# A change to a kernel

A Trainium2 kernel in raw Bass. Each change is traced through the code before it is run; then its result is given, and at the end why.

## The inputs

The reference program's inputs, by name, type and shape:

~~~text
x: float32 [16, 64, 128, 128]
L0_conv_wq: float32 [128, 128]
L0_conv_bq: float32 [128]
L0_conv_wk: float32 [128, 128]
L0_conv_bk: float32 [128]
L0_conv_wv: float32 [128, 128]
L0_conv_bv: float32 [128]
L0_conv_wo: float32 [128, 128]
L0_conv_bo: float32 [128]
L0_conv_w1: float32 [128, 512]
L0_conv_b1: float32 [512]
L0_conv_w2: float32 [512, 128]
L0_conv_b2: float32 [128]
L0_conv_ln1_g: float32 [128]
L0_conv_ln1_b: float32 [128]
L0_conv_ln2_g: float32 [128]
L0_conv_ln2_b: float32 [128]
~~~

## The kernel

This version passes the check below.

~~~python
import concourse.bass as bass
from concourse import mybir
from contextlib import ExitStack
F32 = mybir.dt.float32
BF16 = mybir.dt.bfloat16
F32R = mybir.dt.float32r
ALU = mybir.AluOpType
ACT = mybir.ActivationFunctionType
AX = mybir.AxisListType
P = 128
H, D = 8, 16
SEQS = 4
T = SEQS * P
FF = 512
FC = FF // P
HU = 4
UNITS = SEQS * H // HU
VW = 32
EPS = 1e-5
HI, MID, LO = range(3)
REST = 1
Q_PARTS = (HI, HI, HI, MID, MID, LO)
K_PARTS = (HI, MID, LO, HI, MID, HI)
PROD = len(Q_PARTS) * D
STACK_DMAS = 2 * len(Q_PARTS)
MAXROWS = 3
UNROLL = 48
LEAD = 8
DMA = 16
def build(nc, x, wq, bq, wk, bk, wv, bv, wo, bo, w1, b1, w2, b2, g1, be1, g2, be2, out):
    n_seq = x.shape[0] * x.shape[1]
    G = n_seq // SEQS
    LAST = LEAD + (G - LEAD) // UNROLL * UNROLL
    assert UNROLL % 4 == 0 and LEAD < LAST < G
    x_g = x.rearrange("b r k m -> (b r) k m").rearrange("(g s) k m -> g k s m", s=SEQS)
    out_g = out.rearrange("b r k m -> (b r) k m").rearrange("(g s) k m -> g k s m", s=SEQS)
    with ExitStack() as ctx:
        def sb(name, shape, dt=F32):
            return ctx.enter_context(nc.sbuf_tensor(name, shape, dt))
        def sem(name):
            return ctx.enter_context(nc.semaphore(name))
        wq_in, wk_in = sb("wq_in", [P, H, D]), sb("wk_in", [P, H, D])
        wq_parts, wk_parts = sb("wq_parts", [P, 2, P], F32R), sb("wk_parts", [P, 2, P], F32R)
        wv_sb, wo_sb = sb("wv_sb", [P, P]), sb("wo_sb", [P, P])
        w1_sb, w2_sb = sb("w1_sb", [P, FF]), sb("w2_sb", [P, FC, P])
        w1g_sb, w1_parts = sb("w1g_sb", [P, FF]), sb("w1_parts", [P, 2, FF], F32R)
        bq_col, bk_col, bv_col, g1_col, be1_col = (sb(n, [P, 1]) for n in ("bq_col", "bk_col", "bv_col", "g1_col", "be1_col"))
        b1_col = sb("b1_col", [P, FC])
        bo_row, b2_row = sb("bo_row", [P, SEQS, P]), sb("b2_row", [P, SEQS, P])
        be1_row, g1_row = sb("be1_row", [P, SEQS, P]), sb("g1_row", [P, SEQS, P])
        g2_row, be2_row = sb("g2_row", [P, SEQS, P]), sb("be2_row", [P, SEQS, P])
        bv_wide, ident = sb("bv_wide", [P, P]), sb("ident", [P, P])
        minus_half, minus_one, eps_sb = (sb(n, [P, SEQS]) for n in ("minus_half", "minus_one", "eps_sb"))
        pause = sb("pause", [P, 1])
        x_sb = sb("x_sb", [P, 2, SEQS, P])
        xb_sb = sb("xb_sb", [P, 4, SEQS, P])
        xT_sb, xT_parts = sb("xT_sb", [P, 2, T]), sb("xT_parts", [P, 2, T], F32R)
        parts = sb("parts", [P, 2, 6, T], BF16)
        rest_sb = sb("rest_sb", [P, 2, T])
        stack = sb("stack", [PROD + MAXROWS, 4, 2, H, T], BF16)
        v_ones = sb("v_ones", [P, 4, SEQS, H, VW])
        max_sb = sb("max_sb", [P, 2, H, SEQS])
        max_parts = sb("max_parts", [H * SEQS, MAXROWS, P], BF16)
        prob_sb = sb("prob_sb", [P, 4, HU * P])
        ob_sb = sb("ob_sb", [P, 2, HU * P])
        recip = sb("recip", [P, 2, 4 * HU])
        o_sb = sb("o_sb", [P, T])
        onT_sb = sb("onT_sb", [P, T])
        z_sb, n_sb, x1_sb = sb("z_sb", [P, SEQS, P]), sb("n_sb", [P, SEQS, P]), sb("x1_sb", [P, SEQS, P])
        x1g_sb = sb("x1g_sb", [P, SEQS, P])
        nT_parts = sb("nT_parts", [P, 2, T], F32R)
        h_sb = sb("h_sb", [P, FC, T])
        y_sb, m_sb, mg_sb = sb("y_sb", [P, SEQS, P]), sb("m_sb", [P, SEQS, P]), sb("mg_sb", [P, SEQS, P])
        out_sb = sb("out_sb", [P, 2, SEQS, P])
        st1, mv1, ve1, rs1, minus_m1, shift1 = sb("st1", [P, SEQS, 6]), sb("mv1", [P, SEQS, 2]), sb("ve1", [P, SEQS]), *(sb(n, [P, SEQS]) for n in ("rs1", "minus_m1", "shift1"))
        st2, mv2, ve2, rs2, minus_m2, shift2 = sb("st2", [P, SEQS, 6]), sb("mv2", [P, SEQS, 2]), sb("ve2", [P, SEQS]), *(sb(n, [P, SEQS]) for n in ("rs2", "minus_m2", "shift2"))
        s_ps = [ctx.enter_context(nc.psum_tensor(f"s_ps{b}", [P, T], F32)) for b in range(2)]
        sT_ps = [ctx.enter_context(nc.psum_tensor(f"sT_ps{b}", [P, T], F32)) for b in range(2)]
        oT_ps, A, B, C = (ctx.enter_context(nc.psum_tensor(n, [P, T], F32)) for n in ("oT_ps", "bankA", "bankB", "bankC"))
        qk_loaded, qk_made, consts_loaded = sem("qk_loaded"), sem("qk_made"), sem("consts_loaded")
        ident_zero, ident_set, consts_set = sem("ident_zero"), sem("ident_set"), sem("consts_set")
        stack_ones_set = sem("stack_ones_set")
        bv_wide_set, w_products_done, consts_made = sem("bv_wide_set"), sem("w_products_done"), sem("consts_made")
        w1g_set, w_hi_set = sem("w1g_set"), sem("w_hi_set")
        x_loaded = [sem("x_loaded0"), sem("x_loaded1")]
        stack_loaded = [sem("stack_loaded0"), sem("stack_loaded1")]
        max_rows_loaded = sem("max_rows_loaded")
        out_stored = [sem("out_stored0"), sem("out_stored1")]
        xT_done, q_done, k_done, v_done = sem("xT_done"), sem("q_done"), sem("k_done"), sem("v_done")
        s_done, maxT_done, sT_done, pv_done = sem("s_done"), sem("maxT_done"), sem("sT_done"), sem("pv_done")
        wo_done = sem("wo_done")
        nT_done, f1_done, f2_done = sem("nT_done"), sem("f1_done"), sem("f2_done")
        xT_hi, hi_split, v_copied, exp_done = sem("xT_hi"), sem("hi_split"), sem("v_copied"), sem("exp_done")
        nT_hi, h_ready = sem("nT_hi"), sem("h_ready")
        oT_turned, onT_made = sem("oT_turned"), sem("onT_made")
        n_done, m_done = sem("n_done"), sem("m_done")
        rest_made, mid_split, max_done, nT_lo, xT_lo = sem("rest_made"), sem("mid_split"), sem("max_done"), sem("nT_lo"), sem("xT_lo")
        max_hi, max_rest_made, max_mid, max_parts_made = sem("max_hi"), sem("max_rest_made"), sem("max_mid"), sem("max_parts_made")
        recip_made, o_normed = sem("recip_made"), sem("o_normed")
        z_done, st1_done, mv1_done = sem("z_done"), sem("st1_done"), sem("mv1_done")
        y_done, st2_done, mv2_done = sem("y_done"), sem("st2_done"), sem("mv2_done")
        xb_done, lo_split, ve1_done, rs1_done = sem("xb_done"), sem("lo_split"), sem("ve1_done"), sem("rs1_done")
        x1g_done, x1_done, ve2_done, rs2_done = sem("x1g_done"), sem("x1_done"), sem("ve2_done"), sem("rs2_done")
        shift1_done, shift2_done = sem("shift1_done"), sem("shift2_done")
        xT_joined, mg_done, out_ready = sem("xT_joined"), sem("mg_done"), sem("out_ready")
        def live(t, r, lag):
            return not isinstance(t, int) or 0 <= r - lag < G
        def upto(t, r, lag, per=1, plus=0):
            plus += per * (r - lag)
            if isinstance(t, int):
                return min(plus, per * G) if plus > 0 else None
            return t * per + plus if plus else t * per
        def upto_dma(t, r, lag, before=0, per=DMA):
            plus = per * ((r - lag) // 2 + 1 - before)
            if isinstance(t, int):
                return plus if plus > 0 else None
            return t * (per // 2) + plus if plus else t * (per // 2)
        def sT_unit(u):
            return (4, u + 4) if u < 4 else (3, u - 4)
        def iterate(eng, step, begin, first, last, lags):
            for r in range(begin, first):
                step(0, r)
            with eng.Fori(first, last - UNROLL + 1, UNROLL) as t:
                for r in range(UNROLL):
                    step(t, r)
            for r in range(last, G + lags):
                step(0, r)
        N_QK, N_CONST, N_SET, N_MADE = 4, 12 + 2 * H, 4, 4
        block = ctx.enter_context(nc.Block())
        @block.sync
        def _(sp):
            def row(v):
                return v.rearrange("(a b m) -> a b m", a=1, b=1).broadcast_to([P, SEQS, P])
            def col(v):
                return v.rearrange("(p a) -> p a", a=1)
            def by_feature(v):
                return v.rearrange("(h d a) -> d h a", h=H, a=1)
            sp.dma_start(x_sb[:, 0], x_g[0]).then_inc(x_loaded[0], DMA)
            for dst, src in ((wq_in[:].rearrange("p h d -> p (h d)"), wq), (wk_in[:].rearrange("p h d -> p (h d)"), wk),
                             (bq_col[:], by_feature(bq)), (bk_col[:], by_feature(bk))):
                sp.dma_start(dst, src, allow_slow_non_contiguous=True).then_inc(qk_loaded, DMA)
            for dst, src in ((wv_sb[:], wv), (w1_sb[:], w1),
                             (w2_sb[:], w2.rearrange("(c p) m -> p c m", p=P)),
                             (g1_col[:], col(g1)), (be1_col[:], col(be1)),
                             (b1_col[:], b1.rearrange("(c p) -> p c", p=P)),
                             (bo_row[:], row(bo)), (b2_row[:], row(b2)), (be1_row[:], row(be1)),
                             (g1_row[:], row(g1)), (g2_row[:], row(g2)), (be2_row[:], row(be2))):
                sp.dma_start(dst, src, allow_slow_non_contiguous=True).then_inc(consts_loaded, DMA)
            for h in range(H):
                at = (h % HU) * VW + (h // HU) * D
                sp.dma_start(wo_sb[at:at + D], wo[h * D:(h + 1) * D]).then_inc(consts_loaded, DMA)
                sp.dma_start(bv_col[at:at + D], col(bv[h * D:(h + 1) * D]),
                             allow_slow_non_contiguous=True).then_inc(consts_loaded, DMA)
            def step(t, r):
                if live(t, r, 3):
                    sp.wait_ge(max_parts_made, upto(t, r, 3, plus=1))
                    for part in range(MAXROWS):
                        sp.dma_start(stack[PROD + part:PROD + part + 1, (r - 3) % 4, 0],
                                     max_parts[:, part]).then_inc(max_rows_loaded, DMA)
                if live(t, r, -1):
                    if (v := upto(t, r, 0)) is not None:
                        sp.wait_ge(xT_done, v)
                    if (v := upto(t, r, 0)) is not None:
                        sp.wait_ge(xb_done, v)
                    sp.dma_start(x_sb[:, (r + 1) % 2], x_g[t + (r + 1)]).then_inc(x_loaded[(r + 1) % 2], DMA)
                if live(t, r, 7):
                    sp.wait_ge(out_ready, upto(t, r, 7, plus=1))
                    sp.dma_start(out_g[t + (r - 7)], out_sb[:, (r - 7) % 2]).then_inc(out_stored[(r - 7) % 2], DMA)
                if live(t, r, 0):
                    sp.wait_ge(lo_split, upto(t, r, 0, per=2, plus=2))
                    for j in range(len(Q_PARTS)):
                        for c, part in enumerate((Q_PARTS[j], K_PARTS[j])):
                            sp.dma_start(stack[j * D:(j + 1) * D, r % 4, c].rearrange("d h x -> d (h x)"),
                                         parts[:, r % 2, 3 * c + part]).then_inc(stack_loaded[r % 2], DMA)
            iterate(sp, step, 0, LEAD, LAST, 7)
            sp.wait_ge(out_stored[(G - 2) % 2], upto_dma(0, G - 2, 0))
            sp.wait_ge(out_stored[(G - 1) % 2], upto_dma(0, G - 1, 0))
        @block.gpsimd
        def _(pool):
            pool.memset(ident[:], 0.0).then_inc(ident_zero, 1)
            pool.wait_ge(ident_zero, 1)
            pool.affine_select(out=ident[:], in_=ident[:], compare_op=ALU.not_equal, fill=1.0, base=0,
                               pattern=[[-1, P]], channel_multiplier=1).then_inc(ident_set, 1)
            pool.memset(v_ones[:], 1.0).then_inc(consts_set, 1)
            pool.memset(minus_half[:], -0.5).then_inc(consts_set, 1)
            pool.memset(minus_one[:], -1.0).then_inc(consts_set, 1)
            pool.memset(eps_sb[:], EPS).then_inc(consts_set, 1)
            pool.wait_ge(consts_set, N_SET)
            pool.memset(stack[PROD:PROD + MAXROWS, 0:2, 1], 1.0).then_inc(stack_ones_set, 1)
            def lo_part(t, r, c):
                pool.wait_ge(mid_split, upto(t, r, 0, per=2, plus=c + 1))
                if (v := upto_dma(t, r, 0, before=1, per=STACK_DMAS * DMA)) is not None:
                    pool.wait_ge(stack_loaded[r % 2], v)
                pool.tensor_tensor(parts[:, r % 2, 3 * c + LO], rest_sb[:, c], parts[:, r % 2, 3 * c + MID],
                                   ALU.subtract).then_inc(lo_split, 1)
            def normalise(t, r, half):
                pool.wait_ge(recip_made, upto(t, r, 4, per=2, plus=half + 1))
                if (v := upto(t, r, 4)) is not None:
                    pool.wait_ge(onT_made, v)
                pool.tensor_tensor(o_sb[:, 2 * half * P:2 * (half + 1) * P].rearrange("p (c d) -> p c d", d=D),
                                   ob_sb[:, half].rearrange("p (c w) -> p c w", w=VW)[:, :, 0:D],
                                   recip[:, half].unsqueeze(2).broadcast_to([P, 4 * HU, D]), ALU.mult).then_inc(o_normed, 1)
            def step(t, r):
                if live(t, r, 1):
                    pool.wait_ge(x_loaded[(r - 1) % 2], upto_dma(t, r, 1))
                    if (v := upto(t, r, 5, plus=1)) is not None:
                        pool.wait_ge(z_done, v)
                    pool.tensor_tensor(xb_sb[:, (r - 1) % 4], x_sb[:, (r - 1) % 2], bo_row[:],
                                       ALU.add).then_inc(xb_done, 1)
                if live(t, r, 4):
                    normalise(t, r, 0)
                if live(t, r, 5):
                    pool.wait_ge(n_done, upto(t, r, 5, plus=1))
                    if (v := upto(t, r, 5)) is not None:
                        pool.wait_ge(x1_done, v)
                    pool.tensor_tensor(x1g_sb[:], n_sb[:], g1_row[:], ALU.mult).then_inc(x1g_done, 1)
                    pool.wait_ge(x1g_done, upto(t, r, 5, plus=1))
                    if (v := upto(t, r, 5, per=2)) is not None:
                        pool.wait_ge(y_done, v)
                    pool.tensor_tensor(x1_sb[:], x1g_sb[:], be1_row[:], ALU.add).then_inc(x1_done, 1)
                if live(t, r, 0):
                    lo_part(t, r, 0)
                if live(t, r, 0):
                    lo_part(t, r, 1)
                if live(t, r, 4):
                    normalise(t, r, 1)
                if live(t, r, 0):
                    pool.wait_ge(xT_lo, upto(t, r, 0, plus=1))
                    if (v := upto(t, r, 1)) is not None:
                        pool.wait_ge(v_done, v)
                    pool.tensor_tensor(xT_sb[:, r % 2], xT_parts[:, HI].bitcast(F32), xT_parts[:, REST].bitcast(F32),
                                       ALU.add).then_inc(xT_joined, 1)
                if live(t, r, 6):
                    pool.wait_ge(mv2_done, upto(t, r, 6, plus=1))
                    if (v := upto(t, r, 6)) is not None:
                        pool.wait_ge(m_done, v)
                    pool.tensor_tensor(minus_m2[:], mv2[:, :, 0], minus_one[:], ALU.mult)
                    pool.tensor_tensor(ve2[:], mv2[:, :, 1], eps_sb[:], ALU.add).then_inc(ve2_done, 1)
                    pool.wait_ge(ve2_done, upto(t, r, 6, plus=1))
                    pool.tensor_tensor(rs2[:], ve2[:], minus_half[:], ALU.pow).then_inc(rs2_done, 1)
                    pool.wait_ge(rs2_done, upto(t, r, 6, plus=1))
                    pool.tensor_tensor(shift2[:], minus_m2[:], rs2[:], ALU.mult).then_inc(shift2_done, 1)
                if live(t, r, 4):
                    pool.wait_ge(mv1_done, upto(t, r, 4, plus=1))
                    if (v := upto(t, r, 4)) is not None:
                        pool.wait_ge(n_done, v)
                    pool.tensor_tensor(minus_m1[:], mv1[:, :, 0], minus_one[:], ALU.mult)
                    pool.tensor_tensor(ve1[:], mv1[:, :, 1], eps_sb[:], ALU.add).then_inc(ve1_done, 1)
                    pool.wait_ge(ve1_done, upto(t, r, 4, plus=1))
                    pool.tensor_tensor(rs1[:], ve1[:], minus_half[:], ALU.pow).then_inc(rs1_done, 1)
                    pool.wait_ge(rs1_done, upto(t, r, 4, plus=1))
                    pool.tensor_tensor(shift1[:], minus_m1[:], rs1[:], ALU.mult).then_inc(shift1_done, 1)
                if live(t, r, 6):
                    pool.wait_ge(m_done, upto(t, r, 6, plus=1))
                    if (v := upto(t, r, 6)) is not None:
                        pool.wait_ge(out_ready, v)
                    pool.tensor_tensor(mg_sb[:], m_sb[:], g2_row[:], ALU.mult).then_inc(mg_done, 1)
                    pool.wait_ge(mg_done, upto(t, r, 6, plus=1))
                    if (v := upto_dma(t, r, 6, before=1)) is not None:
                        pool.wait_ge(out_stored[(r - 6) % 2], v)
                    pool.tensor_tensor(out_sb[:, (r - 6) % 2], mg_sb[:], be2_row[:], ALU.add).then_inc(out_ready, 1)
            pool.wait_ge(stack_ones_set, 1)
            step(0, 0)
            pool.wait_ge(xT_joined, 1)
            pool.memset(stack[PROD:PROD + MAXROWS, 2:4, 1], 1.0).then_inc(stack_ones_set, 1)
            pool.wait_ge(stack_ones_set, 2)
            pool.wait_ge(consts_loaded, N_CONST * DMA)
            pool.wait_ge(consts_made, N_MADE)
            iterate(pool, step, 1, LEAD, LAST, 6)
        @block.scalar
        def _(act):
            act.wait_ge(qk_loaded, N_QK * DMA)
            def hi_part(t, r, c):
                act.wait_ge((q_done, k_done)[c], upto(t, r, 0, plus=1))
                if (v := upto_dma(t, r, 0, before=1, per=STACK_DMAS * DMA)) is not None:
                    act.wait_ge(stack_loaded[r % 2], v)
                act.activation(parts[:, r % 2, 3 * c + HI], (B, A)[c][:], ACT.Identity,
                               bias=(bq_col, bk_col)[c][:]).then_inc(hi_split, 1)
            def relu(t, r, c):
                act.wait_ge(f1_done, upto(t, r, 5, per=FC, plus=c + 1))
                if (v := upto(t, r, 5, per=2)) is not None:
                    act.wait_ge(f2_done, v)
                act.activation(h_sb[:, c], (C, B)[c % 2][:], ACT.Relu, bias=b1_col[:, c:c + 1]).then_inc(h_ready, 1)
            def step(t, r):
                for u in range(UNITS):
                    lag, unit = sT_unit(u)
                    if live(t, r, lag):
                        n = (UNITS * (r - lag) + unit)
                        act.wait_ge(sT_done, upto(t, r, lag, per=UNITS, plus=unit + 1))
                        if (v := upto(t, r, lag, per=UNITS, plus=unit - 3)) is not None:
                            act.wait_ge(pv_done, v)
                        act.activation(prob_sb[:, n % 4], sT_ps[n % 2][:], ACT.Exp,
                                       scale=float(D) ** -0.5).then_inc(exp_done, 1)
                    if u == 0 and live(t, r, 5):
                        act.wait_ge(shift1_done, upto(t, r, 5, plus=1))
                        if (v := upto(t, r, 5)) is not None:
                            act.wait_ge(nT_done, v)
                        if (v := upto(t, r, 5)) is not None:
                            act.wait_ge(x1g_done, v)
                        for s in range(SEQS):
                            ins = act.activation(n_sb[:, s], z_sb[:, s], ACT.Identity, bias=shift1[:, s:s + 1],
                                                 scale=rs1[:, s:s + 1])
                        ins.then_inc(n_done, 1)
                    if u == 7 and live(t, r, 6):
                        act.wait_ge(shift2_done, upto(t, r, 6, plus=1))
                        if (v := upto(t, r, 6)) is not None:
                            act.wait_ge(mg_done, v)
                        for s in range(SEQS):
                            ins = act.activation(m_sb[:, s], y_sb[:, s], ACT.Identity, bias=shift2[:, s:s + 1],
                                                 scale=rs2[:, s:s + 1])
                        ins.then_inc(m_done, 1)
                    if u == 1 and live(t, r, 0):
                        act.wait_ge(xT_done, upto(t, r, 0, plus=1))
                        if (v := upto(t, r, 0)) is not None:
                            act.wait_ge(k_done, v)
                        if (v := upto(t, r, 0)) is not None:
                            act.wait_ge(xT_joined, v)
                        act.activation(xT_parts[:, HI], C[:], ACT.Copy).then_inc(xT_hi, 1)
                    if u == 2 and live(t, r, 1):
                        act.wait_ge(v_done, upto(t, r, 1, plus=1))
                        if (v := upto(t, r, 4, per=UNITS)) is not None:
                            act.wait_ge(pv_done, v)
                        act.activation(v_ones[:, (r - 1) % 4, :, :, 0:D],
                                       A[:].rearrange("p (s h d) -> p s h d", s=SEQS, h=H),
                                       ACT.Copy).then_inc(v_copied, 1)
                    if u == 2 and live(t, r, 5):
                        act.wait_ge(nT_done, upto(t, r, 5, plus=1))
                        if (v := upto(t, r, 5, per=FC)) is not None:
                            act.wait_ge(f1_done, v)
                        act.activation(nT_parts[:, HI], C[:], ACT.Copy).then_inc(nT_hi, 1)
                    if u == 2 and live(t, r, 0):
                        hi_part(t, r, 0)
                    if u == 3 and live(t, r, 0):
                        hi_part(t, r, 1)
                    if u in (3, 4, 5, 6) and live(t, r, 5):
                        relu(t, r, u - 3)
            step(0, 0)
            act.wait_ge(consts_loaded, N_CONST * DMA)
            act.wait_ge(consts_set, N_SET)
            step(0, 1)
            act.wait_ge(consts_made, N_MADE)
            iterate(act, step, 2, LEAD, LAST, 6)
        @block.vector
        def _(dve):
            dve.wait_ge(qk_loaded, N_QK * DMA)
            for k, (w_parts, w_in) in enumerate(((wq_parts, wq_in), (wk_parts, wk_in))):
                w_hi, w_rest = (w_parts[:, part].rearrange("p (d h) -> p h d", h=H) for part in (HI, REST))
                dve.tensor_copy(w_hi, w_in[:]).then_inc(w_hi_set, 1)
                dve.wait_ge(w_hi_set, k + 1)
                dve.tensor_tensor(w_rest, w_in[:], w_hi.bitcast(F32), ALU.subtract).then_inc(qk_made, 1)
            def rest(t, r, c):
                dve.wait_ge(hi_split, upto(t, r, 0, per=2, plus=c + 1))
                if (v := upto(t, r, 0, per=2, plus=c - 1)) is not None:
                    dve.wait_ge(lo_split, v)
                dve.scalar_tensor_tensor(rest_sb[:, c], (B, A)[c][:], (bq_col, bk_col)[c][:],
                                         parts[:, r % 2, 3 * c + HI], ALU.add, ALU.subtract).then_inc(rest_made, 1)
            def mid(t, r, c):
                dve.wait_ge(rest_made, upto(t, r, 0, per=2, plus=c + 1))
                if (v := upto_dma(t, r, 0, before=1, per=STACK_DMAS * DMA)) is not None:
                    dve.wait_ge(stack_loaded[r % 2], v)
                dve.tensor_copy(parts[:, r % 2, 3 * c + MID], rest_sb[:, c]).then_inc(mid_split, 1)
            def turn_out(t, r, half):
                dve.wait_ge(pv_done, upto(t, r, 4, per=UNITS, plus=4 * half + 4))
                if (v := upto(t, r, 4, per=2, plus=half)) is not None:
                    dve.wait_ge(o_normed, v)
                dve.transpose(ob_sb[:, half].rearrange("p (s b f d) -> p s f b d", s=2, b=4, f=2),
                              oT_ps[:].rearrange("p (s f b q) -> p s f b q", s=2, f=2, b=4)).then_inc(oT_turned, 1)
            def invert(t, r, half):
                dve.wait_ge(oT_turned, upto(t, r, 4, per=2, plus=half + 1))
                dve.reciprocal(recip[:, half], ob_sb[:, half].rearrange("p (c w) -> p c w", w=VW)[:, :, D]).then_inc(recip_made, 1)
            def turn_back(t, r):
                dve.wait_ge(o_normed, upto(t, r, 4, per=2, plus=2))
                if (v := upto(t, r, 4)) is not None:
                    dve.wait_ge(wo_done, v)
                dve.transpose(onT_sb[:], o_sb[:]).then_inc(onT_made, 1)
            def add_y(t, r, half):
                k = 2 * half
                dve.wait_ge(f2_done, upto(t, r, 6, per=2, plus=half + 1))
                dve.wait_ge(x1_done, upto(t, r, 6, plus=1))
                if (v := upto(t, r, 6)) is not None:
                    dve.wait_ge(m_done, v)
                if (v := upto(t, r, 6)) is not None:
                    dve.wait_ge(mv2_done, v)
                dve.tensor_tensor(y_sb[:, k:k + 2], (C, B)[half][:, 0:2 * P].rearrange("p (s m) -> p s m", s=2),
                                  x1_sb[:, k:k + 2], ALU.add).then_inc(y_done, 1)
            def statistics(t, r, lag, src, st, mv, st_done, mv_done, mv_used):
                for s in range(SEQS):
                    ins = dve.bn_stats(st[:, s], src[:, s])
                ins.then_inc(st_done, 1)
                dve.wait_ge(st_done, upto(t, r, lag, plus=1))
                if (v := upto(t, r, lag)) is not None:
                    dve.wait_ge(mv_used, v)
                dve.memset(pause[:], 0.0)
                for s in range(SEQS):
                    ins = dve.bn_aggr(mv[:, s], st[:, s])
                ins.then_inc(mv_done, 1)
            def step(t, r):
                for u in range(UNITS):
                    if u in (0, 4) and live(t, r, 4):
                        turn_out(t, r, u // 4)
                    if u == 4 and live(t, r, 0):
                        mid(t, r, 1)
                    if u in (0, 1) and live(t, r, 6):
                        add_y(t, r, u)
                    if u == 3 and live(t, r, 0):
                        rest(t, r, 1)
                    if u == 6 and live(t, r, 4):
                        turn_back(t, r)
                    if u == 7 and live(t, r, 4):
                        dve.wait_ge(wo_done, upto(t, r, 4, plus=1))
                        dve.wait_ge(xb_done, upto(t, r, 4, plus=1))
                        if (v := upto(t, r, 4)) is not None:
                            dve.wait_ge(n_done, v)
                        if (v := upto(t, r, 4)) is not None:
                            dve.wait_ge(mv1_done, v)
                        dve.tensor_tensor(z_sb[:], A[:].rearrange("p (s m) -> p s m", s=SEQS), xb_sb[:, (r - 4) % 4],
                                          ALU.add).then_inc(z_done, 1)
                    if u == 7 and live(t, r, 4):
                        dve.wait_ge(z_done, upto(t, r, 4, plus=1))
                        statistics(t, r, 4, z_sb, st1, mv1, st1_done, mv1_done, n_done)
                    if live(t, r, 2):
                        n = UNITS * (r - 2) + u
                        s, half = u // 2, u % 2
                        dve.wait_ge(s_done, upto(t, r, 2, per=UNITS, plus=u + 1))
                        if (v := upto(t, r, 3)) is not None:
                            dve.wait_ge(maxT_done, v)
                        dve.reduce_max(max_sb[:, (r - 2) % 2, half * HU:(half + 1) * HU, s],
                                       s_ps[n % 2][:].rearrange("p (h k) -> p h k", h=HU), AX.X).then_inc(max_done, 1)
                    if u == 0 and live(t, r, 3):
                        mT, max_rest = A[0:H * SEQS, 0:P], A[0:H * SEQS, P:2 * P]
                        dve.wait_ge(maxT_done, upto(t, r, 3, plus=1))
                        if (v := upto(t, r, 3, per=MAXROWS * DMA)) is not None:
                            dve.wait_ge(max_rows_loaded, v)
                        dve.tensor_scalar(max_parts[:, HI], mT, -1.0, None, ALU.mult).then_inc(max_hi, 1)
                        dve.wait_ge(max_hi, upto(t, r, 3, plus=1))
                        dve.scalar_tensor_tensor(max_rest, mT, -1.0, max_parts[:, HI],
                                                 ALU.mult, ALU.subtract).then_inc(max_rest_made, 1)
                        dve.wait_ge(max_rest_made, upto(t, r, 3, plus=1))
                        dve.tensor_copy(max_parts[:, MID], max_rest).then_inc(max_mid, 1)
                        dve.wait_ge(max_mid, upto(t, r, 3, plus=1))
                        dve.tensor_tensor(max_parts[:, LO], max_rest, max_parts[:, MID],
                                          ALU.subtract).then_inc(max_parts_made, 1)
                    if u in (0, 4) and live(t, r, 4):
                        invert(t, r, u // 4)
                    if u == 1 and live(t, r, 0):
                        dve.wait_ge(xT_hi, upto(t, r, 0, plus=1))
                        if (v := upto(t, r, 0)) is not None:
                            dve.wait_ge(k_done, v)
                        dve.tensor_tensor(xT_parts[:, REST], C[:], xT_parts[:, HI].bitcast(F32),
                                          ALU.subtract).then_inc(xT_lo, 1)
                    if u == 2 and live(t, r, 5):
                        dve.wait_ge(nT_hi, upto(t, r, 5, plus=1))
                        if (v := upto(t, r, 5, per=FC)) is not None:
                            dve.wait_ge(f1_done, v)
                        dve.tensor_tensor(nT_parts[:, REST], C[:], nT_parts[:, HI].bitcast(F32),
                                          ALU.subtract).then_inc(nT_lo, 1)
                    if u == 2 and live(t, r, 0):
                        rest(t, r, 0)
                        mid(t, r, 0)
                    if u == 5 and live(t, r, 6):
                        dve.wait_ge(y_done, upto(t, r, 6, per=2, plus=2))
                        statistics(t, r, 6, y_sb, st2, mv2, st2_done, mv2_done, m_done)
            step(0, 0)
            dve.wait_ge(consts_loaded, N_CONST * DMA)
            dve.wait_ge(consts_set, N_SET)
            dve.wait_ge(ident_set, 1)
            dve.tensor_scalar(w1g_sb[:], w1_sb[:], g1_col[:], None, ALU.mult).then_inc(w1g_set, 1)
            dve.wait_ge(w1g_set, 1)
            dve.tensor_copy(w1_parts[:, HI], w1g_sb[:]).then_inc(w_hi_set, 1)
            dve.wait_ge(w_hi_set, 3)
            dve.tensor_tensor(w1_parts[:, REST], w1g_sb[:], w1_parts[:, HI].bitcast(F32), ALU.subtract).then_inc(consts_made, 1)
            dve.tensor_scalar(bv_wide[:], ident[:], 0.0, bv_col[:], ALU.mult, ALU.add).then_inc(bv_wide_set, 1)
            dve.tensor_tensor(be1_row[:], be1_row[:], b2_row[:], ALU.add).then_inc(consts_made, 1)
            dve.wait_ge(w_products_done, 2)
            dve.tensor_tensor(bo_row[:], s_ps[0][:].rearrange("p (s m) -> p s m", s=SEQS), bo_row[:],
                              ALU.add).then_inc(consts_made, 1)
            dve.tensor_tensor(b1_col[:], s_ps[1][:, 0:FC], b1_col[:], ALU.add).then_inc(consts_made, 1)
            iterate(dve, step, 1, LEAD, LAST, 6)
        @block.tensor
        def _(pe):
            pe.wait_ge(ident_set, 1)
            pe.wait_ge(qk_made, 2)
            def transposes(bank, srcs):
                for k, src in enumerate(srcs):
                    ins = pe.transpose(bank[:, k * P:(k + 1) * P], src, ident[:])
                return ins
            def three_products(bank, w, xs):
                for k, (a, b) in enumerate(((HI, HI), (HI, REST), (REST, HI))):
                    ins = pe.matmul(bank, w[:, a], xs[:, b], start=k == 0, stop=k == 2)
                return ins
            def hidden(t, r, c):
                if c == 0:
                    pe.wait_ge(nT_lo, upto(t, r, 5, plus=1))
                elif c == 1:
                    pe.wait_ge(rest_made, upto(t, r, 0, per=2, plus=1))
                    if not live(t, r, 0) and (v := upto(t, r, 6, per=2, plus=2)) is not None:
                        pe.wait_ge(y_done, v)
                else:
                    pe.wait_ge(h_ready, upto(t, r, 5, per=FC, plus=c - 1))
                three_products((C, B)[c % 2][:], w1_parts[:, :, c * P:(c + 1) * P], nT_parts).then_inc(f1_done, 1)
            def down(t, r, lag, half):
                for s in range(2):
                    tok = slice((2 * half + s) * P, (2 * half + s + 1) * P)
                    for c in range(FC):
                        if s == 0:
                            pe.wait_ge(h_ready, upto(t, r, lag, per=FC, plus=max(c + 1, FC - 1)))
                        ins = pe.matmul((C, B)[half][:, s * P:(s + 1) * P], h_sb[:, c, tok], w2_sb[:, c],
                                        start=c == 0, stop=c == FC - 1)
                ins.then_inc(f2_done, 1)
            def attend(t, r, lag, first, half):
                for unit in range(first, first + 4):
                    n, s = UNITS * (r - lag) + unit, unit // 2
                    pe.wait_ge(exp_done, upto(t, r, lag, per=UNITS, plus=unit + 1))
                    if unit == 0:
                        pe.wait_ge(v_copied, upto(t, r, lag, plus=1))
                    if unit == first:
                        if (v := upto(t, r, lag, per=2, plus=half)) is not None:
                            pe.wait_ge(oT_turned, v)
                    for j in range(HU):
                        h = HU * (unit % 2) + j
                        ins = pe.matmul(oT_ps[j * VW:(j + 1) * VW, (unit % 4) * P:(unit % 4 + 1) * P],
                                        v_ones[:, (r - lag) % 4, s, h], prob_sb[:, n % 4, j * P:(j + 1) * P],
                                        start=True, stop=True)
                    ins.then_inc(pv_done, 1)
            def step(t, r):
                for u in range(UNITS):
                    if live(t, r, 2):
                        n, s = UNITS * (r - 2) + u, u // 2
                        tok = slice(s * P, (s + 1) * P)
                        if u == 0:
                            pe.wait_ge(stack_loaded[(r - 2) % 2], upto_dma(t, r, 2, per=STACK_DMAS * DMA))
                        if (v := upto(t, r, 2, per=UNITS, plus=u - 1)) is not None:
                            pe.wait_ge(max_done, v)
                        for j in range(HU):
                            h = HU * (u % 2) + j
                            ins = pe.matmul(s_ps[n % 2][:, j * P:(j + 1) * P], stack[0:PROD, (r - 2) % 4, 0, h, tok],
                                            stack[0:PROD, (r - 2) % 4, 1, h, tok], start=True, stop=True)
                        ins.then_inc(s_done, 1)
                    lag, unit = sT_unit(u)
                    if live(t, r, lag):
                        n, s = UNITS * (r - lag) + unit, unit // 2
                        tok = slice(s * P, (s + 1) * P)
                        if unit == 0:
                            pe.wait_ge(max_rows_loaded, upto(t, r, lag, per=MAXROWS * DMA, plus=MAXROWS * DMA))
                        if (v := upto(t, r, lag, per=UNITS, plus=unit - 1)) is not None:
                            pe.wait_ge(exp_done, v)
                        for j in range(HU):
                            h = HU * (unit % 2) + j
                            ins = pe.matmul(sT_ps[n % 2][:, j * P:(j + 1) * P], stack[:, (r - lag) % 4, 1, h, tok],
                                            stack[:, (r - lag) % 4, 0, h, tok], start=True, stop=True)
                        ins.then_inc(sT_done, 1)
                    if u == 0:
                        if live(t, r, 3):
                            pe.wait_ge(max_done, upto(t, r, 3, per=UNITS, plus=UNITS))
                            if (v := upto(t, r, 5, plus=1)) is not None:
                                pe.wait_ge(z_done, v)
                            pe.transpose(A[0:H * SEQS, 0:P], max_sb[:, (r - 3) % 2].rearrange("p h s -> p (h s)"),
                                         ident[:]).then_inc(maxT_done, 1)
                        if live(t, r, 6):
                            down(t, r, 6, 1)
                    if u == 1:
                        if live(t, r, 0):
                            pe.wait_ge(x_loaded[r % 2], upto_dma(t, r, 0))
                            if (v := upto(t, r, 6, per=2, plus=1)) is not None:
                                pe.wait_ge(y_done, v)
                            transposes(C, [x_sb[:, r % 2, s] for s in range(SEQS)]).then_inc(xT_done, 1)
                    if u == 2:
                        if live(t, r, 1):
                            pe.wait_ge(xT_joined, upto(t, r, 1, plus=1))
                            if live(t, r, 3):
                                pe.wait_ge(max_parts_made, upto(t, r, 3, plus=1))
                            else:
                                pe.wait_ge(rest_made, upto(t, r, 1, per=2, plus=2))
                            for s in range(SEQS):
                                ins = pe.matmul(A[:, s * P:(s + 1) * P], xT_sb[:, (r - 1) % 2, s * P:(s + 1) * P],
                                                wv_sb[:], start=True, stop=True)
                            ins.then_inc(v_done, 1)
                        if live(t, r, 5):
                            pe.wait_ge(n_done, upto(t, r, 5, plus=1))
                            pe.wait_ge(xT_lo, upto(t, r, 0, plus=1))
                            if not live(t, r, 0) and (v := upto(t, r, 6, per=2, plus=1)) is not None:
                                pe.wait_ge(y_done, v)
                            transposes(C, [n_sb[:, s] for s in range(SEQS)]).then_inc(nT_done, 1)
                        if live(t, r, 0):
                            if (v := upto(t, r, 6, per=2, plus=2)) is not None:
                                pe.wait_ge(y_done, v)
                            elif (v := upto(t, r, 0, per=2)) is not None:
                                pe.wait_ge(rest_made, v)
                            pe.wait_ge(xT_lo, upto(t, r, 0, plus=1))
                            three_products(B[:], wq_parts[:], xT_parts).then_inc(q_done, 1)
                    if u == 3:
                        if live(t, r, 0):
                            if (v := upto(t, r, 1, plus=1)) is not None:
                                pe.wait_ge(v_copied, v)
                            three_products(A[:], wk_parts[:], xT_parts).then_inc(k_done, 1)
                        if live(t, r, 5):
                            hidden(t, r, 0)
                    if u == 4:
                        if live(t, r, 5):
                            hidden(t, r, 1)
                    if u == 5:
                        if live(t, r, 5):
                            hidden(t, r, 2)
                    if u == 6:
                        if live(t, r, 5):
                            hidden(t, r, 3)
                        if live(t, r, 4):
                            pe.wait_ge(onT_made, upto(t, r, 4, plus=1))
                            pe.wait_ge(rest_made, upto(t, r, 0, per=2, plus=2))
                            if not live(t, r, 0):
                                pe.wait_ge(v_copied, upto(t, r, 1, plus=1))
                                if live(t, r, 3):
                                    pe.wait_ge(max_parts_made, upto(t, r, 3, plus=1))
                                elif (v := upto(t, r, 5, plus=1)) is not None:
                                    pe.wait_ge(z_done, v)
                            for s in range(SEQS):
                                ins = pe.matmul(A[:, s * P:(s + 1) * P], onT_sb[:, s * P:(s + 1) * P], wo_sb[:],
                                                start=True, stop=True)
                            ins.then_inc(wo_done, 1)
                    if u == 7 and live(t, r, 5):
                        down(t, r, 5, 0)
                    if u in (3, 7):
                        half = 1 if u == 3 else 0
                        lag, first = sT_unit(u - 3)
                        if live(t, r, lag):
                            attend(t, r, lag, first, half)
            step(0, 0)
            pe.wait_ge(consts_loaded, N_CONST * DMA)
            pe.wait_ge(consts_set, N_SET)
            pe.wait_ge(bv_wide_set, 1)
            for s in range(SEQS):
                ins = pe.matmul(s_ps[0][:, s * P:(s + 1) * P], bv_wide[:], wo_sb[:], start=True, stop=True)
            ins.then_inc(w_products_done, 1)
            for c in range(FC):
                ins = pe.matmul(s_ps[1][:, c:c + 1], w1_sb[:, c * P:(c + 1) * P], be1_col[:], start=True, stop=True)
            ins.then_inc(w_products_done, 1)
            step(0, 1)
            pe.wait_ge(consts_made, N_MADE)
            pe.wait_ge(stack_ones_set, 2)
            iterate(pe, step, 2, LEAD, LAST, 6)
NAMES = ["wq", "bq", "wk", "bk", "wv", "bv", "wo", "bo", "w1", "b1", "w2", "b2", "ln1_g", "ln1_b", "ln2_g", "ln2_b"]
def kernel(**inputs):
    import numpy as _np
    import concourse.bacc as _bacc
    from concourse import mybir as _mybir
    from concourse.bass_utils import run_bass_kernel_spmd as _run
    nc = _bacc.Bacc("TRN2", target_bir_lowering=False, num_devices=1)
    arrays, args = {}, []
    for name in ["x"] + ["L0_conv_" + n for n in NAMES]:
        a = _np.ascontiguousarray(inputs[name])
        arrays[f"in_{name}"] = a
        args.append(nc.dram_tensor(f"in_{name}", a.shape, _mybir.dt.from_np(a.dtype), kind="ExternalInput").ap())
    out = nc.dram_tensor("out", arrays["in_x"].shape, F32, kind="ExternalOutput").ap()
    build(nc, *args, out)
    return _run(nc, [arrays], core_ids=[0]).results[0]["out"]
~~~

## The check

Each version is built for the chip and then run in the instruction-level simulator with its race detector on. The run must end, and the outputs must be finite and agree with the reference within bounds. A version can fail by a data race, a semaphore race, a deadlock, NaN or inf, wrong values, a read of memory that it has not written, or a refusal by the build. The simulator fills memory that was never written with NaN and refuses most reads of bytes that still belong to an earlier tile. The race detector takes semaphore waits and drains, with what follows from them, as order. Queue order serves between TensorE's matmuls and transposes, except in the row-tile case below; on another engine it does not order a compute instruction's write after an earlier compute instruction's read, whatever the distance. It also counts as data races, when nothing orders them, two engines on one PSUM bank and 32-partition quadrant, reads included; two matmuls from different row tiles of one tiling mode into one bank and quadrant; and two Pool instructions in which different Q7 cores both read or both write the same 16 partitions, the cores being counted from each operand's start partition. A wait on an engine's compute instruction covers its earlier compute instructions. Most reads of SBUF or PSUM bytes last written under another tensor's name are refused, padding included.

## Change 1, to the kernel above

~~~diff
--- before.py
+++ after.py
@@ -167,9 +167,9 @@
                     sp.wait_ge(out_ready, upto(t, r, 7, plus=1))
                     sp.dma_start(out_g[t + (r - 7)], out_sb[:, (r - 7) % 2]).then_inc(out_stored[(r - 7) % 2], DMA)
                 if live(t, r, 0):
-                    sp.wait_ge(lo_split, upto(t, r, 0, per=2, plus=2))
-                    for j in range(len(Q_PARTS)):
-                        for c, part in enumerate((Q_PARTS[j], K_PARTS[j])):
+                    for c, order in enumerate((Q_PARTS, K_PARTS)):
+                        sp.wait_ge(lo_split, upto(t, r, 0, per=2, plus=c + 1))
+                        for j, part in enumerate(order):
                             sp.dma_start(stack[j * D:(j + 1) * D, r % 4, c].rearrange("d h x -> d (h x)"),
                                          parts[:, r % 2, 3 * c + part]).then_inc(stack_loaded[r % 2], DMA)
             iterate(sp, step, 0, LEAD, LAST, 7)
~~~

### Trace

1. One hunk, in the `sync` block's `step`. The single wait `lo_split >= 2r+2` is replaced by a wait inside a loop over `c`: `2r+1` for c=0, `2r+2` for c=1. The loop nest is swapped: six Q copies first, then six K copies. Buffers: `parts[:, r % 2, 3 * c + part]` is read, `stack[0:96, r % 4, c]` is written. Semaphores: `lo_split` (waited), `stack_loaded[r % 2]` (incremented). No shape changes.

2. Index check. Each (j, c) pair still occurs once: `order[j]` is `Q_PARTS[j]` or `K_PARTS[j]`, giving the same 16 rows `j*D:(j+1)*D`. At r=0 the waits are 1 and 2; at r=5, 11 and 12. `upto` with int t clamps at 2G; for r=G-1 the values are 2G-1 and 2G. Twelve increments of 16 per group, 192 in all, match `STACK_DMAS * DMA`.

3. Are Q's source parts finished when `lo_split` reaches 2r+1? Pool runs `lo_part(t, r, 0)` before `lo_part(t, r, 1)`. The first waits `mid_split >= 2r+1`; DVE's `mid(0)` waits `rest_made >= 2r+1`, and `rest(0)` waits `hi_split >= 2r+1`, which ACT's `hi_part(0)` posts. HI, MID and LO of c=0 are therefore complete. The RAW side closes on this chain.

4. Can `stack_loaded` be met by the wrong increments? PE waits for group r-2's full count at u=0 of step r. Group r's Q copies, on the same parity, need `q_done` r+1, which PE posts at u=2 of that step, after that wait. Pool, ACT and DVE also wait for group r-2's copies before writing the same `parts` slot. This closes.

5. WAR on `stack`: who last reads slot r%4 before group r overwrites it? The slot held group r-4. The `S` products read it at lag 2, in step r-2. `sT_unit(u)` gives (4, u+4) for u<4, so in step r, at u=0..3, PE still computes units 4..7 of group r-4, reading `stack[:, (r - lag) % 4, 1, h, tok]` and `stack[:, (r - lag) % 4, 0, h, tok]`. For r=4 this is group 0, slot 0; u=3 is unit 7, s=3, tokens 384:512, heads 4..7. The Q copies at r=4 write `stack[..., 0, 0]` across all heads and tokens, so the bytes overlap.

6. Which PE instruction did the old wait reach? `lo_split` 2r+2 needs `mid(1)`, `rest(1)`, `hi_part(1)`, which waits `k_done`. PE issues the K product in u=3, after that iteration's `sT` product. Matmuls complete in program order, as the Trainium skill's TensorE page states, so `k_done` covered unit 7.

7. Which PE instruction does the new wait reach? `lo_split` 2r+1 leads through `hi_part(0)` to `q_done`, issued at u=2 of step r. The `sT` product of unit 7 comes in the next u iteration. For r=4: Q copies need `lo_split >= 9`, hence `q_done >= 5`; unit 7 posts `sT_done` 8, after it on PE.

8. Could another wait on that chain supply the missing order? ACT before `hi_part(0)` waits `sT_done` only to plus 7 (unit 6). DVE before `mid(0)` waits `s_done` up to u=2, `maxT_done`, `nT_hi` and `xT_hi`, all from u=2 or earlier. Pool before `lo_part(0)` waits `recip_made` for half 0, whose `pv_done` covers units 0..3 of group r-4 attended in step r-1, and `n_done`, from ACT's u=0. SP's own earlier waits in step r (`max_parts_made`, `xT_done`, `xb_done`, `out_ready`) reach no later than u=0 of step r. None covers unit 7.

9. Does PE delay unit 7 behind anything that makes overlap real? Its `sT` at u=3 waits `exp_done` at 8(r-4)+6 and `S` at u=3 waits `max_done`. Typical timing may let it finish before three elementwise stages and the copy. No semaphore says so; queue order on PE does not bind a DMA from SP. The question from step 5 stays open as a fault.

10. K copies keep the `2r+2` wait and so keep `k_done`; their WAR remains ordered.

11. Weighing: values would probably come out right by timing, counts agree and no cycle is added. The fault is the Q copies' write to `stack[0:96, r%4, 0]` unordered against PE's unit-7 read of group r-4, first at r=4 and in every full step after. A detector working from semaphore order should report a data race there.

Verdict before the run: it fails with a data race (chance of passing: 4 in 100).

### Result

The version failed with a data race.

~~~text
RaceCondition: Single-core race (core 0)
WRITE(stack) without proper synchronization with prior op READ(stack) which is PE instruction #198, but this WRITE is only synchronized with PE instructions through #193. The current op is SDMA packets on HWDGE queue of SP (qSPDynamicHW) engines 0,1,2,3,4,5,6,7,8,9,10,11,12,13,14,15 (#92 on engine 0).
Prior Instruction I-19223 :  PE Matmult wait:S[exp_done]>=6 out=[dt.float32@sT_ps1_set:[[512, 128], [1, 128]]] in=[dt.bfloat16@stack_set+2432:[[32768, 99], [1, 128]], dt.bfloat16@stack_set+6528:[[32768, 99], [1, 128]]] start_tensor_calc=True stop_tensor_calc=True tile_size=(128, 128) tile_position=(0, 0) 
Current Instruction I-163 :  SP DMACopy wait:S[lo_split]>=9 out=[dt.bfloat16@stack_set:[[32768, 16], [512, 8], [1, 512]]] in=[dt.bfloat16@parts_set:[[6144, 128], [1, 1], [1, 512]]] queue=qSPDynamicHW mode=Copy oob_is_err=True cce_op=AluOpType.bypass single_packet=False ant_dge_precooked=False  update:S[stack_loaded0]+=16
~~~

## Trying a fix

Steps 5 to 7 found it. The write waits `lo_split>=9`, which reaches PE only through #193; read #198, waiting `exp_done>=6`, is group 0's unit 7. SP must wait for its `sT_done` before Q copies; unlike `k_done`, this leaves Q independent of K's product.

~~~diff
--- before.py
+++ after.py
@@ -168,4 +168,6 @@
                     sp.dma_start(out_g[t + (r - 7)], out_sb[:, (r - 7) % 2]).then_inc(out_stored[(r - 7) % 2], DMA)
                 if live(t, r, 0):
+                    if (v := upto(t, r, 4, per=UNITS, plus=UNITS)) is not None:
+                        sp.wait_ge(sT_done, v)
                     for c, order in enumerate((Q_PARTS, K_PARTS)):
                         sp.wait_ge(lo_split, upto(t, r, 0, per=2, plus=c + 1))
~~~

At r=4 the new wait is `sT_done >= 8`, all units of group 0; earlier groups get none, since their slots are fresh. No cycle arises: unit 7 precedes the K product on PE, which the old wait already required. Early Q increments of `stack_loaded` still follow group r-2's counted ones, through `hi_part(0)`. The remaining risk is a semaphore race hidden by the first message, which seems small. Chance of passing: 93 in 100.

The patched version passed the check.

The pass confirms that ordering the Q copies after unit 7's read closes the reported race and leaves no other fault that the check finds; the patched version was not run on a chip. The patch cures the fault: each Q copy writes every head and token of its rows, so no narrower wait would do. It gives up the overlap of the Q copies with unit 7; K's copies keep their later wait. No other place needs mending.

## Why change 1 failed

A semaphore wait or a drain, or what follows from them, must order a compute engine's last read of a buffer before a DMA overwrites it: PE's queue cannot order SP's DMA, and between the two the detector counts only semaphore waits and drains, with what follows from them. Before the change the shared `lo_split` wait, by way of `k_done`, gave that order for both halves of the slot.

On a chip the order is missing too, since engines are independent and unsynchronised access is a hazard (skill overview). But both PE waits before the read, `max_done` and `exp_done` at u=3, are already met on the path to `lo_split` 9: `reduce_max` of u=2 and the exp of u=2 precede `rest(0)` and `hi_part(0)`. PE has little to hold it, so whether a copy would overtake is unclear; not run.

The trace in hindsight. The forecast was right, by the real cause; steps 5 to 7 decided it, and the pass of the patched version bears them out.

Step 9 is false in "three elementwise stages": `hi_part`, `rest`, `mid` and `lo_part` make four.

Step 8's answer, that no other wait supplies the order, is borne out by the message: none reaches past #193. Step 11's guess that the failing version's values would probably come out right was not tested. The run of the patched version showed no second fault.

To carry over. When a wait on a shared counter is lowered so that a write can start earlier, follow both the old and the new count back to the last instruction they cover on each engine that uses the destination. The count may have been ordering a reuse of that buffer as well as the data being written.
